# First full version of the fused cross-attention adjacency and top-2 mixture-of-experts kernel in raw Bass: five hand-synchronised engine streams, split fp32r matmuls, lagged expert pipeline

A Trainium2 kernel in raw Bass, reviewed for correctness before it was run.

## The reference

~~~python
import numpy as np
import jax
import jax.numpy as jnp
def _softmax(x, axis=-1):
    return jax.nn.softmax(x, axis=axis)
def _gelu(x):
    return jax.nn.gelu(x, approximate=True)
def _silu(x):
    return jax.nn.silu(x)
def _sigmoid(x):
    return jax.nn.sigmoid(x)
def _layernorm(x, axis=-1, eps=1e-05):
    m = jnp.mean(x, axis=axis, keepdims=True)
    v = jnp.var(x, axis=axis, keepdims=True)
    return (x - m) / jnp.sqrt(v + eps)
def _scatter_add(tgt, idx, src, axis=0):
    return tgt.at[idx].add(src)
def _segment_sum(src, seg, n):
    return jax.ops.segment_sum(src, seg, n)
kernel_name = 'mk_xattn_ffn_d1_seqx_r8_5e5ba4'
def setup_inputs(seed: int=0):
    np.random.seed(seed)
    _w = jnp.asarray
    def _rec_inputs():
        import jax
        import jax.numpy as jnp
        _rk = jax.random.key(seed)
        x = 0.5 + 0.2887 * jax.random.normal(jax.random.fold_in(_rk, 1), (4, 256, 256), jnp.float32)
        _lenS = 256 - jax.random.randint(jax.random.fold_in(_rk, 7), (4,), 0, max(1, 256 // 4) + 1, jnp.int32)
        _lenS2 = 256 - jax.random.randint(jax.random.fold_in(_rk, 8), (4,), 0, max(1, 256 // 4) + 1, jnp.int32)
        _ctx_512P = jax.random.normal(jax.random.fold_in(_rk, 11), (4, 16, 64), jnp.float32)
        _ctx_512c = jax.random.dirichlet(jax.random.fold_in(_rk, 511), 0.3 * jnp.ones((16,), jnp.float32), (4, 256))
        _ctx_512t = jnp.einsum('bsk,bkd->bsd', _ctx_512c, _ctx_512P)
        _ctx_512t = _ctx_512t * jax.lax.rsqrt(jnp.mean(jnp.square(_ctx_512t)) + 1e-12) * 0.953939
        ctx_512 = -0.000392918 + 0.999932 * (_ctx_512t + 0.3 * jax.random.normal(jax.random.fold_in(_rk, 611), (4, 256, 64), jnp.float32))
        return (x, ctx_512)
    x, ctx_512 = _rec_inputs()
    def _L0_xattn_setup():
        import jax, jax.numpy as jnp
        import numpy as np
        B, N, D = (16, 256, 64)
        H = 4
        TOP_K_RATIO = 0.3
        key = jax.random.key(seed)
        k1, k2, k3, k4 = jax.random.split(key, 4)
        h = jax.random.normal(k1, (B, N, D), dtype=jnp.float32)
        adj_raw = jax.random.uniform(k2, (B, N, N), dtype=jnp.float32)
        lim = 1.0 / np.sqrt(D)
        Wq = jax.random.uniform(k3, (D, D), minval=-lim, maxval=lim, dtype=jnp.float32)
        Wk = jax.random.uniform(k4, (D, D), minval=-lim, maxval=lim, dtype=jnp.float32)
        gamma_raw = jnp.float32(-0.85)
        return {'h': h, 'adj_raw': adj_raw, 'Wq': Wq, 'Wk': Wk, 'gamma_raw': gamma_raw}
    _L0_xattn_all = _L0_xattn_setup()
    _L0_xattn_in = {k: v for k, v in _L0_xattn_all.items() if k in ('Wq', 'Wk', 'gamma_raw')}
    del _L0_xattn_all
    def _L0_ffn_setup():
        import jax, jax.numpy as jnp
        import numpy as np
        NUM_EXPERTS = 8
        HIDDEN = 256
        INTER = 256
        TOP_K = 2
        key = jax.random.key(seed)
        ks = jax.random.split(key, 7)
        hidden_states = jax.random.normal(ks[0], (4, 256, HIDDEN), dtype=jnp.float32)
        gate_w = jax.random.normal(ks[1], (HIDDEN, NUM_EXPERTS), dtype=jnp.float32) * 0.02
        fc1_w = jax.random.normal(ks[2], (NUM_EXPERTS, HIDDEN, INTER), dtype=jnp.float32) * 0.02
        fc1_b = jnp.zeros((NUM_EXPERTS, INTER), dtype=jnp.float32)
        fc2_w = jax.random.normal(ks[3], (NUM_EXPERTS, INTER, HIDDEN), dtype=jnp.float32) * 0.02
        fc2_b = jnp.zeros((NUM_EXPERTS, HIDDEN), dtype=jnp.float32)
        alpha = jax.random.normal(ks[4], (NUM_EXPERTS,), dtype=jnp.float32)
        return {'hidden_states': hidden_states, 'gate_w': gate_w, 'fc1_w': fc1_w, 'fc1_b': fc1_b, 'fc2_w': fc2_w, 'fc2_b': fc2_b, 'alpha': alpha}
    _L0_ffn_all = _L0_ffn_setup()
    _L0_ffn_in = {k: v for k, v in _L0_ffn_all.items() if k in ('gate_w', 'fc1_w', 'fc1_b', 'fc2_w', 'fc2_b', 'alpha')}
    del _L0_ffn_all
    return {'x': x, 'ctx_512': ctx_512, 'L0_xattn_Wq': _L0_xattn_in['Wq'], 'L0_xattn_Wk': _L0_xattn_in['Wk'], 'L0_xattn_gamma_raw': _L0_xattn_in['gamma_raw'], 'L0_ffn_gate_w': _L0_ffn_in['gate_w'], 'L0_ffn_fc1_w': _L0_ffn_in['fc1_w'], 'L0_ffn_fc1_b': _L0_ffn_in['fc1_b'], 'L0_ffn_fc2_w': _L0_ffn_in['fc2_w'], 'L0_ffn_fc2_b': _L0_ffn_in['fc2_b'], 'L0_ffn_alpha': _L0_ffn_in['alpha']}
def reference(x, ctx_512, L0_xattn_Wq, L0_xattn_Wk, L0_xattn_gamma_raw, L0_ffn_gate_w, L0_ffn_fc1_w, L0_ffn_fc1_b, L0_ffn_fc2_w, L0_ffn_fc2_b, L0_ffn_alpha):
    import jax
    import jax.numpy as jnp
    def _L0_xattn_ref(h, adj_raw, Wq, Wk, gamma_raw):
        import jax, jax.numpy as jnp
        import numpy as np
        B, N, D = (16, 256, 64)
        H = 4
        TOP_K_RATIO = 0.3
        b, n, dm = h.shape
        d = dm // H
        Q = (h @ Wq.T).reshape(b, n, H, d).transpose(0, 2, 1, 3)
        K = (h @ Wk.T).reshape(b, n, H, d).transpose(0, 2, 1, 3)
        sim = jnp.einsum('bhnd,bhmd->bnm', Q, K) / (jnp.sqrt(jnp.float32(d)) * H)
        k = max(1, int(n * TOP_K_RATIO))
        topk_vals = jax.lax.top_k(sim, k)[0]
        threshold = topk_vals[:, :, -1:]
        sparse_mask = (sim >= threshold).astype(sim.dtype)
        A_learned = jax.nn.sigmoid(sim) * sparse_mask
        A_learned = (A_learned + jnp.swapaxes(A_learned, -1, -2)) * 0.5
        gamma = jax.nn.sigmoid(gamma_raw)
        return (1.0 - gamma) * adj_raw + gamma * A_learned
    def _L0_ffn_ref(hidden_states, gate_w, fc1_w, fc1_b, fc2_w, fc2_b, alpha):
        import jax, jax.numpy as jnp
        import numpy as np
        NUM_EXPERTS = 8
        HIDDEN = 256
        INTER = 256
        TOP_K = 2
        B, S, H = hidden_states.shape
        x = hidden_states.reshape(-1, H)
        probs = jax.nn.softmax(x @ gate_w, axis=-1)
        gate_score, gate_idx = jax.lax.top_k(probs, TOP_K)
        gate_score = gate_score / jnp.sum(gate_score, axis=-1, keepdims=True)
        onehot = jax.nn.one_hot(gate_idx, NUM_EXPERTS, dtype=x.dtype)
        combine = jnp.einsum('tk,tke->te', gate_score, onehot) * alpha[None, :]
        h = jnp.einsum('th,ehi->eti', x, fc1_w) + fc1_b[:, None, :]
        h = jax.nn.gelu(h, approximate=False)
        y = jnp.einsum('eti,eih->eth', h, fc2_w) + fc2_b[:, None, :]
        out = jnp.einsum('eth,te->th', y, combine)
        return out.reshape(B, S, H)
    x = x + _L0_xattn_ref(ctx_512, _layernorm(x, axis=-1), L0_xattn_Wq, L0_xattn_Wk, L0_xattn_gamma_raw)
    x = x + _L0_ffn_ref(_layernorm(x, axis=-1), L0_ffn_gate_w, L0_ffn_fc1_w, L0_ffn_fc1_b, L0_ffn_fc2_w, L0_ffn_fc2_b, L0_ffn_alpha)
    return x
_drawn_inputs = setup_inputs
def setup_inputs(seed=0):
    import zlib
    import numpy as np
    out = dict(_drawn_inputs(seed))
    spreads = {'L0_ffn_fc1_b': (0.0, 0.66), 'L0_ffn_fc2_b': (0.0, 0.1)}
    factors = {}
    for name, (base, spread) in spreads.items():
        noise = np.random.default_rng([zlib.crc32(name.encode()), seed]).standard_normal(out[name].shape)
        drawn = base * np.exp(spread * noise) if base else spread * noise
        out[name] = jnp.asarray(drawn.astype(out[name].dtype))
    for name, factor in factors.items():
        out[name] = (out[name] * factor).astype(out[name].dtype)
    return out
~~~

## The kernel

A first version; none has passed the check yet.

The kernel computes both residual blocks in one launch. It forms the similarity as ctx·(WqᵀWk)·ctxᵀ, finds the 76th largest value per row with ten max/match_replace rounds, adds the masked half and its transpose to the normalised input, then runs eight experts per batch with top-2 weights. Expert matmuls use float32r high and low parts to keep near-fp32 accuracy. While one batch runs its experts, the search, mask, residual and normalisation of the next batch are spread over the steps, and the down projection trails the up projection by two steps.

~~~python
from contextlib import ExitStack
import concourse.bass as bass
from concourse import mybir
P = 128
ALU = mybir.AluOpType
ACT = mybir.ActivationFunctionType
F32 = mybir.dt.float32
F32R = mybir.dt.float32r
U32 = mybir.dt.uint32
TOP_K_RATIO = 0.3
HEADS = 4
LN_EPS = 1e-5
REPLACED = -3.0e38
MASK_STEP, XN_STEP = 6, 7
LAG = 2
def xattn_moe_program(nc, x, ctx_t, wq, wk, gamma, gate_w, w1, b1, w2, b2, alpha, identity, iota, out):
    HID = x.shape[2]
    D, TOKENS = ctx_t.shape
    EXPERTS = w1.shape[1]
    N = HID
    BATCHES = TOKENS // N
    TILES = N // P
    CH = HID // P
    STEPS = BATCHES * EXPERTS
    SIM_SCALE = 1.0 / ((D // HEADS) ** 0.5 * HEADS)
    TOP_K = max(1, int(N * TOP_K_RATIO))
    ROUNDS = (TOP_K + 7) // 8
    LAST = (TOP_K - 1) % 8
    with ExitStack() as ctx:
        def sb(name, shape, dt=F32):
            return ctx.enter_context(nc.sbuf_tensor(name, shape, dt))
        def bank(name):
            return ctx.enter_context(nc.psum_tensor(name, [P, 512], F32))
        def sem(name):
            return ctx.enter_context(nc.semaphore(name))
        ctx_sb = sb("ctx_sb", [D, TOKENS])
        wq_sb = sb("wq_sb", [D, D])
        wk_sb = sb("wk_sb", [D, D])
        x_sb = sb("x_sb", [P, BATCHES, TILES, HID])
        gamma_sb = sb("gamma_sb", [P, 1])
        alpha_sb = sb("alpha_sb", [P, EXPERTS])
        gate_sb = sb("gate_sb", [P, CH, EXPERTS])
        w1_sb = sb("w1_sb", [P, EXPERTS, CH, HID])
        w2_sb = sb("w2_sb", [P, EXPERTS, CH, HID])
        b1_sb = sb("b1_sb", [P, EXPERTS, CH])
        b2_sb = sb("b2_sb", [EXPERTS, HID])
        ident_sb = sb("ident_sb", [P, P])
        iota_sb = sb("iota_sb", [P, EXPERTS])
        gate_hi = sb("gate_hi", [P, CH, EXPERTS], F32R)
        gate_lo = sb("gate_lo", [P, CH, EXPERTS], F32R)
        w1_hi = sb("w1_hi", [P, EXPERTS, CH, HID], F32R)
        w1_lo = sb("w1_lo", [P, EXPERTS, CH, HID], F32R)
        w2_hi = sb("w2_hi", [P, EXPERTS, CH, HID], F32R)
        w2_lo = sb("w2_lo", [P, EXPERTS, CH, HID], F32R)
        m_sb = sb("m_sb", [D, D])
        u_sb = sb("u_sb", [D, TOKENS])
        sim = sb("sim", [P, BATCHES, TILES, N])
        left = sb("left", [P, TILES, N])
        top8 = sb("top8", [P, TILES, 8])
        half = sb("half", [P, BATCHES, TILES, N])
        gam = sb("gam", [P, 4])
        stats = sb("stats", [P, TILES, 6])
        mv1 = sb("mv1", [P, BATCHES, TILES, 2])
        veps1 = sb("veps1", [P, BATCHES, TILES])
        rstd1 = sb("rstd1", [P, BATCHES, TILES])
        mul1 = sb("mul1", [P, BATCHES, TILES])
        add1 = sb("add1", [P, BATCHES, TILES])
        stats2 = sb("stats2", [P, TILES, 6])
        mv2 = sb("mv2", [P, BATCHES, TILES, 2])
        veps2 = sb("veps2", [P, BATCHES, TILES])
        rstd2 = sb("rstd2", [P, BATCHES, TILES])
        neg_half = sb("neg_half", [P, TILES])
        x1 = sb("x1", [P, BATCHES, TILES, HID])
        xn = sb("xn", [P, TILES, HID])
        xt_hi = sb("xt_hi", [P, 2, CH, N], F32R)
        xt_lo = sb("xt_lo", [P, 2, CH, N], F32R)
        logits = sb("logits", [P, TILES, EXPERTS])
        best = sb("best", [P, TILES, 8])
        best_at = sb("best_at", [P, TILES, 8], U32)
        best_f = sb("best_f", [P, TILES, 2])
        gap = sb("gap", [P, TILES])
        gap_th = sb("gap_th", [P, TILES])
        score = sb("score", [P, 2, TILES])
        pick = sb("pick", [P, 2, TILES, EXPERTS])
        comb = sb("comb", [P, BATCHES, TILES, EXPERTS])
        comb_t = sb("comb_t", [EXPERTS, TILES, P])
        h_act = sb("h_act", [P, 2, CH, N])
        h_hi = sb("h_hi", [P, LAG + 1, CH, N], F32R)
        h_lo = sb("h_lo", [P, LAG + 1, CH, N], F32R)
        acc = sb("acc", [P, 2, TILES, HID])
        p_h = [bank("p_h0"), bank("p_h1")]
        p_y = [bank("p_y0"), bank("p_y1")]
        p_s = bank("p_s")
        p_a = bank("p_a")
        p_x = bank("p_x")
        p_g = bank("p_g")
        def tiled(b):
            return b[:, :].rearrange("p (t n) -> p t n", t=TILES)
        attn_in = sem("attn_in")
        x_in = [sem(f"x_in{b}") for b in range(BATCHES)]
        small_in = sem("small_in")
        w1_in = [sem(f"w1_in{e}") for e in range(EXPERTS)]
        w2_in = [sem(f"w2_in{e}") for e in range(EXPERTS)]
        out_done = sem("out_done")
        m_ready = sem("m_ready")
        m_copied = sem("m_copied")
        u_ready = sem("u_ready")
        u_copied = sem("u_copied")
        sim_ready = sem("sim_ready")
        sim_copied = sem("sim_copied")
        gam_th = sem("gam_th")
        gam_ready = sem("gam_ready")
        sig_th = sem("sig_th")
        sig_ready = sem("sig_ready")
        search = sem("search")
        masked = sem("masked")
        masked_t = sem("masked_t")
        ln1_stats = sem("ln1_stats")
        ln1_agg = sem("ln1_agg")
        ln1_veps = sem("ln1_veps")
        ln1_rstd = sem("ln1_rstd")
        ln1_mul = sem("ln1_mul")
        base_ready = sem("base_ready")
        base_sum = sem("base_sum")
        x1_ready = sem("x1_ready")
        ln2_stats = sem("ln2_stats")
        ln2_agg = sem("ln2_agg")
        ln2_veps = sem("ln2_veps")
        ln2_rstd = sem("ln2_rstd")
        xn_ready = sem("xn_ready")
        xn_t = sem("xn_t")
        xt_hi_ready = sem("xt_hi_ready")
        xt_lo_ready = sem("xt_lo_ready")
        gate_hi_ready = sem("gate_hi_ready")
        gate_lo_ready = sem("gate_lo_ready")
        logits_ready = sem("logits_ready")
        gating = sem("gating")
        gap_ready = sem("gap_ready")
        gap_th_ready = sem("gap_th_ready")
        comb_ready = sem("comb_ready")
        comb_tr = sem("comb_tr")
        comb_t_ready = sem("comb_t_ready")
        b2_ready = sem("b2_ready")
        acc_init = sem("acc_init")
        const_set = sem("const_set")
        w1_hi_ready = sem("w1_hi_ready")
        w1_lo_ready = sem("w1_lo_ready")
        w2_hi_ready = sem("w2_hi_ready")
        w2_lo_ready = sem("w2_lo_ready")
        h_ready = sem("h_ready")
        h_act_ready = sem("h_act_ready")
        h_hi_ready = sem("h_hi_ready")
        h_lo_ready = sem("h_lo_ready")
        y_ready = sem("y_ready")
        y_added = sem("y_added")
        block = ctx.enter_context(nc.Block())
        @block.sync
        def _(sp):
            sp.dma_start(wq_sb[:], wq).then_inc(attn_in, 16)
            sp.dma_start(wk_sb[:], wk).then_inc(attn_in, 16)
            sp.dma_start(ctx_sb[:], ctx_t).then_inc(attn_in, 16)
            sp.dma_start(x_sb[:, 0], x[:, 0:TILES]).then_inc(x_in[0], 16)
            for dst, src in ((gamma_sb, gamma), (ident_sb, identity), (gate_sb, gate_w), (iota_sb, iota),
                             (alpha_sb, alpha), (b1_sb, b1), (b2_sb, b2)):
                sp.dma_start(dst[:], src).then_inc(small_in, 16)
            for e in range(EXPERTS):
                sp.dma_start(w1_sb[:, e], w1[:, e]).then_inc(w1_in[e], 16)
                sp.dma_start(w2_sb[:, e], w2[:, e]).then_inc(w2_in[e], 16)
                if e == 1:
                    for b in range(1, BATCHES):
                        sp.dma_start(x_sb[:, b], x[:, b * TILES:(b + 1) * TILES]).then_inc(x_in[b], 16)
            for b in range(BATCHES):
                sp.wait_ge(y_added, (b + 1) * EXPERTS)
                sp.dma_start(out[:, b * TILES:(b + 1) * TILES], acc[:, b % 2]).then_inc(out_done, 16)
            sp.wait_ge(out_done, 16 * BATCHES)
        SMALL_IN = 16 * 7
        @block.tensor
        def _(pe):
            def similarities():
                pe.wait_ge(attn_in, 48)
                nc.tensor.matmul(p_g[0:D, 0:D], wq_sb[:], wk_sb[:], start=True, stop=True).then_inc(m_ready, 1)
                pe.wait_ge(m_copied, 1)
                for b in range(BATCHES):
                    dst = (p_a, p_x, p_y[0], p_y[1])[b]
                    nc.tensor.matmul(dst[0:D, 0:N], m_sb[:], ctx_sb[:, b * N:(b + 1) * N], start=True,
                                     stop=True).then_inc(u_ready, 1)
                    if b == 0:
                        sim_of(0)
                for b in range(1, BATCHES):
                    sim_of(b)
            def sim_of(b):
                pe.wait_ge(u_copied, b + 1)
                dst = tiled((p_s, p_h[0], p_h[1], p_g)[b])
                for t in range(TILES):
                    n0 = b * N + t * P
                    last = nc.tensor.matmul(dst[:, t, :], u_sb[:, n0:n0 + P], ctx_sb[:, b * N:(b + 1) * N],
                                            start=True, stop=True)
                last.then_inc(sim_ready, 1)
            def transpose_masked(b):
                pe.wait_ge(masked, b + 1)
                if b == 0:
                    pe.wait_ge(small_in, SMALL_IN)
                    pe.wait_ge(u_copied, BATCHES)
                else:
                    pe.wait_ge(acc_init, b)
                for t in range(TILES):
                    for r in range(TILES):
                        last = nc.tensor.transpose(tiled(p_a)[:, t, r * P:(r + 1) * P],
                                                   half[:, b, r, t * P:(t + 1) * P], ident_sb[:])
                last.then_inc(masked_t, 1)
            def transpose_xn(b):
                pe.wait_ge(xn_ready, b + 1)
                if b >= 1:
                    pe.wait_ge(xt_lo_ready, b)
                for k in range(CH):
                    for t in range(TILES):
                        last = nc.tensor.transpose(tiled(p_x)[:, k, t * P:(t + 1) * P],
                                                   xn[:, t, k * P:(k + 1) * P], ident_sb[:])
                last.then_inc(xn_t, 1)
            def gate(b):
                if b == 0:
                    pe.wait_ge(gate_lo_ready, 1)
                    pe.wait_ge(sim_copied, BATCHES)
                else:
                    pe.wait_ge(comb_t_ready, b)
                for t in range(TILES):
                    dst = p_g[:, t * EXPERTS:(t + 1) * EXPERTS]
                    pairs = [(xh, g, k) for k in range(CH) for xh in (xt_hi, xt_lo) for g in (gate_hi, gate_lo)]
                    for n, (xh, g, k) in enumerate(pairs):
                        last = nc.tensor.matmul(dst, xh[:, b % 2, k, t * P:(t + 1) * P], g[:, k, :],
                                                start=n == 0, stop=n == len(pairs) - 1)
                last.then_inc(logits_ready, 1)
            def transpose_comb(b):
                pe.wait_ge(comb_ready, b + 1)
                for t in range(TILES):
                    last = nc.tensor.transpose(p_g[0:EXPERTS, 64 + t * P:64 + (t + 1) * P], comb[:, b, t, :],
                                               ident_sb[:])
                last.then_inc(comb_tr, 1)
            def bias_sums(b):
                pe.wait_ge(comb_t_ready, b + 1)
                pe.wait_ge(x1_ready, b + 1)
                for t in range(TILES):
                    last = nc.tensor.matmul(tiled(p_a)[:, t, :], comb_t[:, t, :], b2_sb[:], start=True, stop=True)
                last.then_inc(b2_ready, 1)
            def up(s):
                b, e = divmod(s, EXPERTS)
                if e == 0:
                    pe.wait_ge(xt_lo_ready, b + 1)
                if b == 0:
                    pe.wait_ge(w1_lo_ready, e + 1)
                if s >= 2:
                    pe.wait_ge(h_act_ready, s - 1)
                else:
                    pe.wait_ge(sim_copied, BATCHES)
                for c in range(CH):
                    dst = tiled(p_h[s % 2])[:, c, :]
                    trio = [(w, v, k) for w, v in ((w1_hi, xt_hi), (w1_lo, xt_hi), (w1_hi, xt_lo)) for k in range(CH)]
                    for n, (w, v, k) in enumerate(trio):
                        last = nc.tensor.matmul(dst, w[:, e, k, c * P:(c + 1) * P], v[:, b % 2, k, :],
                                                start=n == 0, stop=n == len(trio) - 1)
                last.then_inc(h_ready, 1)
            def down(s):
                b, e = divmod(s, EXPERTS)
                pe.wait_ge(h_lo_ready, s + 1)
                if b == 0:
                    pe.wait_ge(w2_lo_ready, e + 1)
                if s >= 2:
                    pe.wait_ge(y_added, s - 1)
                else:
                    pe.wait_ge(u_copied, BATCHES)
                for t in range(TILES):
                    dst = tiled(p_y[s % 2])[:, t, :]
                    trio = [(v, w, k) for v, w in ((h_hi, w2_hi), (h_hi, w2_lo), (h_lo, w2_hi)) for k in range(CH)]
                    for n, (v, w, k) in enumerate(trio):
                        last = nc.tensor.matmul(dst, v[:, s % (LAG + 1), k, t * P:(t + 1) * P], w[:, e, k, :],
                                                start=n == 0, stop=n == len(trio) - 1)
                last.then_inc(y_ready, 1)
            similarities()
            transpose_masked(0)
            transpose_xn(0)
            for s in range(STEPS + LAG):
                b, e = divmod(s, EXPERTS)
                if s < STEPS:
                    if e == 0:
                        pe.wait_ge(xt_lo_ready, b + 1)
                        gate(b)
                    up(s)
                if s < STEPS and e == 1:
                    transpose_comb(b)
                if s >= LAG:
                    down(s - LAG)
                if s < STEPS and e == 1:
                    bias_sums(b)
                if e == MASK_STEP and b + 1 < BATCHES:
                    transpose_masked(b + 1)
                if e == XN_STEP and b + 1 < BATCHES:
                    transpose_xn(b + 1)
        @block.scalar
        def _(act):
            def sim_copy(b):
                act.wait_ge(sim_ready, b + 1)
                nc.scalar.activation(sim[:, b], tiled((p_s, p_h[0], p_h[1], p_g)[b]), ACT.Copy).then_inc(sim_copied, 1)
            def u_copy(b):
                act.wait_ge(u_ready, b + 1)
                nc.scalar.activation(u_sb[:, b * N:(b + 1) * N], (p_a, p_x, p_y[0], p_y[1])[b][0:D, 0:N], ACT.Copy,
                                     scale=SIM_SCALE).then_inc(u_copied, 1)
            def sigmoid(b):
                act.wait_ge(sim_copied, b + 1)
                nc.scalar.activation(half[:, b], sim[:, b], ACT.Tanh, scale=0.5).then_inc(sig_th, 1)
                act.wait_ge(sig_th, b + 1)
                if b == 0:
                    act.wait_ge(gam_ready, 1)
                nc.scalar.activation(half[:, b], half[:, b], ACT.Identity, scale=gam[:, 1:2],
                                     bias=gam[:, 1:2]).then_inc(sig_ready, 1)
            def weight_hi(e, dst, src, arrived, ready):
                act.wait_ge(arrived[e], 16)
                nc.scalar.activation(dst[:, e], src[:, e], ACT.Copy).then_inc(ready, 1)
            def xt_hi_of(b):
                act.wait_ge(xn_t, b + 1)
                if b >= 2:
                    act.wait_ge(h_ready, (b - 1) * EXPERTS)
                nc.scalar.activation(xt_hi[:, b % 2], tiled(p_x), ACT.Copy).then_inc(xt_hi_ready, 1)
            def gelu(s):
                b, e = divmod(s, EXPERTS)
                act.wait_ge(h_ready, s + 1)
                if s >= 2:
                    act.wait_ge(h_lo_ready, s - 1)
                for c in range(CH):
                    last = nc.scalar.activation(h_act[:, s % 2, c], tiled(p_h[s % 2])[:, c, :], ACT.Gelu,
                                                bias=b1_sb[:, e, c:c + 1])
                last.then_inc(h_act_ready, 1)
            def hidden_hi(s):
                act.wait_ge(h_act_ready, s + 1)
                if s > LAG:
                    act.wait_ge(y_ready, s - LAG)
                nc.scalar.activation(h_hi[:, s % (LAG + 1)], h_act[:, s % 2], ACT.Copy).then_inc(h_hi_ready, 1)
            act.wait_ge(m_ready, 1)
            nc.scalar.activation(m_sb[:], p_g[0:D, 0:D], ACT.Copy).then_inc(m_copied, 1)
            u_copy(0)
            sim_copy(0)
            for b in range(1, BATCHES):
                u_copy(b)
            act.wait_ge(small_in, SMALL_IN)
            nc.scalar.activation(gam[:, 0:1], gamma_sb[:], ACT.Tanh, scale=0.5).then_inc(gam_th, 1)
            nc.scalar.activation(gate_hi[:], gate_sb[:], ACT.Copy).then_inc(gate_hi_ready, 1)
            for b in range(1, BATCHES):
                sim_copy(b)
            sigmoid(0)
            for e in range(EXPERTS):
                weight_hi(e, w1_hi, w1_sb, w1_in, w1_hi_ready)
                weight_hi(e, w2_hi, w2_sb, w2_in, w2_hi_ready)
            for b in range(1, BATCHES):
                sigmoid(b)
            xt_hi_of(0)
            for s in range(STEPS):
                b, e = divmod(s, EXPERTS)
                gelu(s)
                hidden_hi(s)
                if e == 0:
                    act.wait_ge(gap_ready, b + 1)
                    nc.scalar.activation(gap_th[:], gap[:], ACT.Tanh, scale=0.5).then_inc(gap_th_ready, 1)
                if e == XN_STEP and b + 1 < BATCHES:
                    xt_hi_of(b + 1)
        @block.gpsimd
        def _(pool):
            def rstd(mv, veps, rs, b, agg, veps_ready, ready):
                pool.wait_ge(agg, b + 1)
                nc.gpsimd.tensor_scalar(veps[:, b, :], mv[:, b, :, 1], LN_EPS, 1.0, ALU.add, ALU.mult).then_inc(
                    veps_ready, 1)
                pool.wait_ge(veps_ready, b + 1)
                nc.gpsimd.tensor_tensor(rs[:, b, :], veps[:, b, :], neg_half[:], ALU.pow).then_inc(ready, 1)
            def weight_lo(e, dst, raw, hi, hi_ready, ready):
                pool.wait_ge(hi_ready, e + 1)
                nc.gpsimd.tensor_tensor(dst[:, e], raw[:, e], hi[:, e], ALU.subtract).then_inc(ready, 1)
            def base(b):
                pool.wait_ge(ln1_mul, b + 1)
                for t in range(TILES):
                    last = nc.gpsimd.tensor_scalar(x_sb[:, b, t], x_sb[:, b, t], mul1[:, b, t:t + 1],
                                                   add1[:, b, t:t + 1], ALU.mult, ALU.add)
                last.then_inc(base_ready, 1)
            def add_masked(b):
                pool.wait_ge(masked, b + 1)
                pool.wait_ge(base_ready, b + 1)
                nc.gpsimd.tensor_tensor(x_sb[:, b], x_sb[:, b], half[:, b], ALU.add).then_inc(base_sum, 1)
            nc.gpsimd.memset(neg_half[:], -0.5).then_inc(const_set, 1)
            pool.wait_ge(const_set, 1)
            rstd(mv1, veps1, rstd1, 0, ln1_agg, ln1_veps, ln1_rstd)
            pool.wait_ge(gate_hi_ready, 1)
            nc.gpsimd.tensor_tensor(gate_lo[:], gate_sb[:], gate_hi[:], ALU.subtract).then_inc(gate_lo_ready, 1)
            base(0)
            for e in range(2):
                weight_lo(e, w1_lo, w1_sb, w1_hi, w1_hi_ready, w1_lo_ready)
                weight_lo(e, w2_lo, w2_sb, w2_hi, w2_hi_ready, w2_lo_ready)
            for b in range(1, BATCHES):
                rstd(mv1, veps1, rstd1, b, ln1_agg, ln1_veps, ln1_rstd)
            add_masked(0)
            for e in range(2, 4):
                weight_lo(e, w1_lo, w1_sb, w1_hi, w1_hi_ready, w1_lo_ready)
                weight_lo(e, w2_lo, w2_sb, w2_hi, w2_hi_ready, w2_lo_ready)
            rstd(mv2, veps2, rstd2, 0, ln2_agg, ln2_veps, ln2_rstd)
            for s in range(STEPS):
                b, e = divmod(s, EXPERTS)
                if b == 0 and e >= 4:
                    weight_lo(e, w1_lo, w1_sb, w1_hi, w1_hi_ready, w1_lo_ready)
                    weight_lo(e, w2_lo, w2_sb, w2_hi, w2_hi_ready, w2_lo_ready)
                pool.wait_ge(h_hi_ready, s + 1)
                if s > LAG:
                    pool.wait_ge(y_ready, s - LAG)
                nc.gpsimd.tensor_tensor(h_lo[:, s % (LAG + 1)], h_act[:, s % 2], h_hi[:, s % (LAG + 1)],
                                        ALU.subtract).then_inc(h_lo_ready, 1)
                if b + 1 < BATCHES:
                    if e == 1:
                        base(b + 1)
                    if e == MASK_STEP:
                        add_masked(b + 1)
                    if e == XN_STEP:
                        rstd(mv2, veps2, rstd2, b + 1, ln2_agg, ln2_veps, ln2_rstd)
        @block.vector
        def _(dve):
            def ln1(b):
                dve.wait_ge(x_in[b], 16)
                if b:
                    dve.wait_ge(ln1_agg, b)
                for t in range(TILES):
                    last = nc.vector.bn_stats(stats[:, t, :], x_sb[:, b, t])
                last.then_inc(ln1_stats, 1)
                dve.wait_ge(ln1_stats, b + 1)
                for t in range(TILES):
                    last = nc.vector.bn_aggr(mv1[:, b, t, :], stats[:, t, :])
                last.then_inc(ln1_agg, 1)
            def ln1_affine(b):
                dve.wait_ge(ln1_rstd, b + 1)
                nc.vector.tensor_scalar(mul1[:, b, :], rstd1[:, b, :], gam[:, 2:3], 1.0, ALU.mult, ALU.add)
                nc.vector.scalar_tensor_tensor(add1[:, b, :], mv1[:, b, :, 0], gam[:, 3:4], rstd1[:, b, :], ALU.mult,
                                               ALU.mult).then_inc(ln1_mul, 1)
            def gamma_terms():
                dve.wait_ge(gam_th, 1)
                nc.vector.tensor_scalar(gam[:, 1:2], gam[:, 0:1], 0.125, 0.125, ALU.mult, ALU.add)
                nc.vector.tensor_scalar(gam[:, 2:3], gam[:, 0:1], -0.5, 0.5, ALU.mult, ALU.add)
                nc.vector.tensor_scalar(gam[:, 3:4], gam[:, 0:1], 0.5, -0.5, ALU.mult, ALU.add).then_inc(gam_ready, 1)
                dve.wait_ge(gam_ready, 1)
            searched = [0]
            def search_rounds(b, rounds):
                for r in rounds:
                    for t in range(TILES):
                        if r > 0:
                            dve.wait_ge(search, searched[0] - TILES + 1)
                        elif b > 0:
                            dve.wait_ge(masked, b)
                        src = sim[:, b, t] if r == 0 else left[:, t]
                        nc.vector.max(top8[:, t], src).then_inc(search, 1)
                        searched[0] += 1
                    if r == ROUNDS - 1:
                        return
                    for t in range(TILES):
                        dve.wait_ge(search, searched[0] - TILES + 1)
                        src = sim[:, b, t] if r == 0 else left[:, t]
                        nc.vector.match_replace(left[:, t], top8[:, t], src, REPLACED).then_inc(search, 1)
                        searched[0] += 1
            def mask(b):
                dve.wait_ge(search, searched[0])
                dve.wait_ge(sig_ready, b + 1)
                for t in range(TILES):
                    last = nc.vector.scalar_tensor_tensor(half[:, b, t], sim[:, b, t], top8[:, t, LAST:LAST + 1],
                                                          half[:, b, t], ALU.is_ge, ALU.mult)
                last.then_inc(masked, 1)
            def residual(b):
                dve.wait_ge(masked_t, b + 1)
                dve.wait_ge(base_sum, b + 1)
                nc.vector.tensor_tensor(x1[:, b], x_sb[:, b], tiled(p_a), ALU.add).then_inc(x1_ready, 1)
                dve.wait_ge(x1_ready, b + 1)
                for t in range(TILES):
                    last = nc.vector.bn_stats(stats2[:, t, :], x1[:, b, t])
                last.then_inc(ln2_stats, 1)
                dve.wait_ge(ln2_stats, b + 1)
                for t in range(TILES):
                    last = nc.vector.bn_aggr(mv2[:, b, t, :], stats2[:, t, :])
                last.then_inc(ln2_agg, 1)
            def normalise(b):
                dve.wait_ge(ln2_rstd, b + 1)
                if b:
                    dve.wait_ge(xn_t, b)
                for t in range(TILES):
                    last = nc.vector.tensor_scalar(xn[:, t], x1[:, b, t], mv2[:, b, t, 0:1], rstd2[:, b, t:t + 1],
                                                   ALU.subtract, ALU.mult)
                last.then_inc(xn_ready, 1)
            def xt_lo_of(b):
                dve.wait_ge(xt_hi_ready, b + 1)
                if b >= 2:
                    dve.wait_ge(h_ready, (b - 1) * EXPERTS)
                nc.vector.tensor_tensor(xt_lo[:, b % 2], tiled(p_x), xt_hi[:, b % 2], ALU.subtract).then_inc(
                    xt_lo_ready, 1)
            gated = [0]
            def step(ins):
                gated[0] += 1
                ins.then_inc(gating, 1)
            def settle():
                dve.wait_ge(gating, gated[0])
            def top2(b):
                dve.wait_ge(logits_ready, b + 1)
                step(nc.vector.tensor_copy(logits[:], p_g[:, 0:TILES * EXPERTS].rearrange("p (t e) -> p t e", t=TILES)))
                settle()
                for t in range(TILES):
                    step(nc.vector.max(best[:, t], logits[:, t]))
                settle()
                nc.vector.tensor_tensor(gap[:], best[:, :, 0], best[:, :, 1], ALU.subtract).then_inc(gap_ready, 1)
                for t in range(TILES):
                    step(nc.vector.max_index(best_at[:, t], best[:, t], logits[:, t]))
                settle()
                step(nc.vector.tensor_copy(best_f[:], best_at[:, :, 0:2]))
                dve.wait_ge(gap_th_ready, b + 1)
                step(nc.vector.tensor_scalar(score[:, 0], gap_th[:], 0.5, 0.5, ALU.mult, ALU.add))
                step(nc.vector.tensor_scalar(score[:, 1], gap_th[:], -0.5, 0.5, ALU.mult, ALU.add))
                settle()
                for j in range(2):
                    for t in range(TILES):
                        step(nc.vector.tensor_scalar(pick[:, j, t], iota_sb[:], best_f[:, t, j:j + 1],
                                                     score[:, j, t:t + 1], ALU.is_equal, ALU.mult))
                settle()
                step(nc.vector.tensor_tensor(pick[:, 0], pick[:, 0], pick[:, 1], ALU.add))
                settle()
                for t in range(TILES):
                    last = nc.vector.tensor_tensor(comb[:, b, t], pick[:, 0, t], alpha_sb[:], ALU.mult)
                last.then_inc(comb_ready, 1)
            def comb_copy(b):
                dve.wait_ge(comb_tr, b + 1)
                nc.vector.tensor_copy(comb_t[:], p_g[0:EXPERTS, 64:64 + N].rearrange("e (t p) -> e t p", t=TILES)
                                      ).then_inc(comb_t_ready, 1)
            def start_acc(b):
                dve.wait_ge(b2_ready, b + 1)
                if b >= 2:
                    dve.wait_ge(out_done, 16 * (b - 1))
                nc.vector.tensor_tensor(acc[:, b % 2], x1[:, b], tiled(p_a), ALU.add).then_inc(acc_init, 1)
                dve.wait_ge(acc_init, b + 1)
            def add_expert(s):
                b, e = divmod(s, EXPERTS)
                dve.wait_ge(y_ready, s + 1)
                if e:
                    dve.wait_ge(y_added, s)
                for t in range(TILES):
                    last = nc.vector.scalar_tensor_tensor(acc[:, b % 2, t], tiled(p_y[s % 2])[:, t, :],
                                                          comb[:, b, t, e:e + 1], acc[:, b % 2, t], ALU.mult, ALU.add)
                last.then_inc(y_added, 1)
            CUT = [0, 2, 4, 6, 8, 10, 10, 10, 10]
            dve.wait_ge(sim_copied, 1)
            search_rounds(0, range(0, 2))
            gamma_terms()
            ln1(0)
            search_rounds(0, range(2, 6))
            ln1_affine(0)
            search_rounds(0, range(6, ROUNDS))
            mask(0)
            for b in range(1, BATCHES):
                ln1(b)
            residual(0)
            for b in range(1, BATCHES):
                ln1_affine(b)
            normalise(0)
            xt_lo_of(0)
            for s in range(STEPS + LAG):
                b, e = divmod(s, EXPERTS)
                nxt = b + 1
                if e == 0 and b < BATCHES:
                    top2(b)
                if e == 1 and b < BATCHES:
                    comb_copy(b)
                if s >= LAG:
                    if (s - LAG) % EXPERTS == 0:
                        start_acc((s - LAG) // EXPERTS)
                    add_expert(s - LAG)
                if nxt < BATCHES:
                    if e == 0:
                        dve.wait_ge(sim_copied, nxt + 1)
                    if CUT[e] < CUT[e + 1]:
                        search_rounds(nxt, range(CUT[e], CUT[e + 1]))
                    if e == MASK_STEP - 1:
                        mask(nxt)
                    if e == MASK_STEP:
                        residual(nxt)
                    if e == XN_STEP:
                        normalise(nxt)
                        xt_lo_of(nxt)
def kernel(x, ctx_512, L0_xattn_Wq, L0_xattn_Wk, L0_xattn_gamma_raw, L0_ffn_gate_w, L0_ffn_fc1_w, L0_ffn_fc1_b,
           L0_ffn_fc2_w, L0_ffn_fc2_b, L0_ffn_alpha):
    import numpy as np
    import concourse.bacc as bacc
    from concourse.bass_utils import run_bass_kernel_spmd
    B, S, H = x.shape
    T = B * S // P
    E = L0_ffn_fc1_w.shape[0]
    C = H // P
    def rows(w):
        return np.asarray(w).reshape(E, C, P, -1).transpose(2, 0, 1, 3)
    arrays = {
        "x": np.asarray(x).reshape(T, P, H).transpose(1, 0, 2),
        "ctx_t": np.asarray(ctx_512).reshape(B * S, -1).T,
        "wq": np.asarray(L0_xattn_Wq),
        "wk": np.asarray(L0_xattn_Wk),
        "gamma": np.broadcast_to(np.asarray(L0_xattn_gamma_raw).reshape(1, 1), (P, 1)),
        "gate_w": np.asarray(L0_ffn_gate_w).reshape(C, P, E).transpose(1, 0, 2),
        "w1": rows(L0_ffn_fc1_w),
        "b1": np.asarray(L0_ffn_fc1_b).reshape(E, C, P).transpose(2, 0, 1),
        "w2": rows(L0_ffn_fc2_w),
        "b2": np.asarray(L0_ffn_fc2_b),
        "alpha": np.broadcast_to(np.asarray(L0_ffn_alpha)[None, :], (P, E)),
        "identity": np.eye(P, dtype=np.float32),
        "iota": np.broadcast_to(np.arange(E, dtype=np.float32)[None, :], (P, E)),
    }
    arrays = {k: np.ascontiguousarray(v) for k, v in arrays.items()}
    nc = bacc.Bacc("TRN2", target_bir_lowering=False, num_devices=1)
    aps = {k: nc.dram_tensor(k, v.shape, mybir.dt.from_np(v.dtype), kind="ExternalInput").ap()
           for k, v in arrays.items()}
    out = nc.dram_tensor("out", (P, T, H), F32, kind="ExternalOutput").ap()
    xattn_moe_program(nc, out=out, **aps)
    result = run_bass_kernel_spmd(nc, [arrays], core_ids=[0]).results[0]["out"]
    return np.ascontiguousarray(np.asarray(result).transpose(1, 0, 2)).reshape(B, S, H)
~~~

## The check

The check is the build for the chip, then a run in the instruction-level simulator with its race detector on. The run must end, and the outputs must be finite and agree with the reference within bounds. The ways it can end:

A. it passes
B. a data race: two accesses to the same memory (SBUF, PSUM or DRAM) that nothing orders, a PSUM bank conflict among them
C. a semaphore race: a wait that different increments can meet, or an increment or clear that is not ordered with a wait and can change what the wait sees
D. deadlock or hang: instructions wait on each other for ever, whether the build finds the cycle, the simulator stops, or the run times out
E. NaN or inf turns up in an output or on the way
F. wrong values: finite, but they differ from the reference by more than the check allows
G. a read of memory that was never written or still holds another tile's data, or an access out of bounds
H. the build refuses the kernel: no space, an operand or instruction that the hardware rules do not allow, or a check of the builder such as low-precision accumulation
I. the chip stops the program with an error

## The review, before the run

**Space.** The large SBUF tensors total about 172 KiB per partition, under the roughly 208 KiB available. Eight `[P, 512]` F32 tensors take exactly eight PSUM banks. Semaphores number under one hundred.

**PSUM reuse, closed.**
- `p_g` holds M, then sim 3, then logits, then the transposed weights. `m_copied`, `sim_copied >= 4`, `comb_ready` and `comb_t_ready` order these.
- `p_a` alternates masked transpose and bias sums under `x1_ready` and `acc_init`.
- `p_x` is protected by `xt_lo_ready`, which follows the ScalarE read.
- `p_h[s % 2]` waits `h_act_ready >= s - 1`, and `p_y[s % 2]` waits `y_added >= s - 1`. Both name the read two steps back.
- Groups sharing a bank run one after another, so clearing written-bits harms no open sum.

**SBUF rings, closed.** `h_act` has two slots, and `gelu(s)` waits `h_lo_ready >= s - 1`. `h_hi` and `h_lo` have three slots, and their writers wait `y_ready >= s - 2`, which is `down(s - 3)`. `xt_hi` and `xt_lo` wait `h_ready >= (b - 1) * 8`. `xn` waits `xn_t`.

**VectorE dependences on itself.** In the search, after two max calls the first replace waits for 1 and the second for 2; the next round waits for 3 and 4. `top8` reuse across batches waits on `masked`. `settle()` covers the routing chain. `stats2` reuse is covered through `ln2_rstd`. Constants reach VectorE through `gam_th`, after ScalarE waited `small_in`.

**Deadlock.** At step 8b, `top2(b)` needs `gap_th_ready`. That needs `gelu(8b)` and `hidden_hi(8b)`, hence `down(8b-3)`, which PE issued at index 8b-1. The step-6 and step-7 chains for the next batch also resolve. Pool's late `weight_lo(4..7)` precedes the `up` that needs it. No cycle found.

**Values.** Rounds: 76 = 9·8 + 4, so `LAST = 3` is right. The tanh forms of gamma, sigmoid and the two-way softmax check algebraically. Transpose blocks, weight layouts and bias partitions agree with the reference. The fp32r split leaves errors far below typical top-k gaps.

**Input DMA semaphores.** `x_in[b]`, `w1_in[e]` and `w2_in[e]` each count one transfer. `attn_in` (48) and `small_in` (112) are waited only at their full totals. All are sound.

**Output DMA semaphore, the doubtful place.** All four stores increment one semaphore: `sp.dma_start(out[...], acc[:, b % 2]).then_inc(out_done, 16)`. SP waits only on `y_added` between stores, never on `out_done`.

VectorE waits on partial totals in `start_acc`: `dve.wait_ge(out_done, 16 * (b - 1))`. For b = 2 this is 16, meant to say that store 0 has finished reading `acc[:, 0]`.

Store 1 is issued once `y_added` reaches 16, after `add_expert(15)` at VectorE index 17. The wait stands at index 18. Store 1 can therefore be in flight, or finished, when the wait is evaluated, and nothing makes it start after store 0 completes. Sixteen counts can come from store 0, store 1 or a mixture.

For b = 3 the threshold is 32, with stores 0, 1 and 2 possibly contributing. The Trainium skill, "DMA: Bandwidth & Descriptors", says two in-flight DMAs sharing a semaphore can satisfy an earlier threshold early, and asks for one semaphore per in-flight slot.

Eight expert steps normally separate the stores, so simulated values would be correct. That distance is timing, not ordering. One semaphore per `acc` slot would close it, since store b is issued only after `start_acc(b)` has waited for store b-2. If the detector treats one queue's stores as completing in order, this suspicion vanishes. The same gap might instead be reported as an unordered overwrite of `acc`.

**Build risks.** GpSimd `ALU.pow` in `tensor_tensor`, and mixed F32/F32R operands on GpSimd, are the least usual instructions. Nothing shown forbids them.

The place deserving least trust is `out_done`.

Chances: A 0.29, B 0.07, C 0.48, D 0.02, E 0.01, F 0.04, G 0.01, H 0.07, I 0.01.

Forecast: C

## The result

The version failed with a semaphore race.

~~~text
SemaphoreRace: DVE (I-2154) waits for semaphore $122 out_done >= 16, which can be met by SP (I-83) (incremented it to 16) and also by SP (I-85) (incremented it to 32): on hardware the wait may pass after either.
~~~

## The repair

A later version passed the same check. Against the failing version:

~~~diff
--- before.py
+++ after.py
@@ -101,7 +101,7 @@
         small_in = sem("small_in")
         w1_in = [sem(f"w1_in{e}") for e in range(EXPERTS)]
         w2_in = [sem(f"w2_in{e}") for e in range(EXPERTS)]
-        out_done = sem("out_done")
+        out_done = [sem(f"out_done{b}") for b in range(BATCHES)]
         m_ready = sem("m_ready")
         m_copied = sem("m_copied")
         u_ready = sem("u_ready")
@@ -171,8 +171,9 @@
                         sp.dma_start(x_sb[:, b], x[:, b * TILES:(b + 1) * TILES]).then_inc(x_in[b], 16)
             for b in range(BATCHES):
                 sp.wait_ge(y_added, (b + 1) * EXPERTS)
-                sp.dma_start(out[:, b * TILES:(b + 1) * TILES], acc[:, b % 2]).then_inc(out_done, 16)
-            sp.wait_ge(out_done, 16 * BATCHES)
+                sp.dma_start(out[:, b * TILES:(b + 1) * TILES], acc[:, b % 2]).then_inc(out_done[b], 16)
+            for b in range(BATCHES):
+                sp.wait_ge(out_done[b], 16)
         SMALL_IN = 16 * 7
         @block.tensor
         def _(pe):
@@ -529,7 +530,7 @@
             def start_acc(b):
                 dve.wait_ge(b2_ready, b + 1)
                 if b >= 2:
-                    dve.wait_ge(out_done, 16 * (b - 1))
+                    dve.wait_ge(out_done[b - 2], 16)
                 nc.vector.tensor_tensor(acc[:, b % 2], x1[:, b], tiled(p_a), ALU.add).then_inc(acc_init, 1)
                 dve.wait_ge(acc_init, b + 1)
             def add_expert(s):
~~~

## Why

**The fault.** All four output stores count on one semaphore, and VectorE reads a partial total of it as the completion of one particular store.

SP issues the stores in a loop: `sp.wait_ge(y_added, (b + 1) * EXPERTS)`, then `sp.dma_start(out[:, b * TILES:(b + 1) * TILES], acc[:, b % 2]).then_inc(out_done, 16)`. `out_done` is not waited on until the loop has ended. Store 1 therefore depends on `y_added`, not on store 0 being finished.

VectorE uses the count in `start_acc`: `dve.wait_ge(out_done, 16 * (b - 1))`. For b = 2 that is 16, intended to mean that store 0 has read `acc[:, 0]` and the slot may be overwritten.

**The order of events.**
- `start_acc(2)` runs at s = LAG + 16 = 18.
- At s = 17 VectorE runs `add_expert(15)`, which brings `y_added` to 16 and releases store 1.
- Store 1 can therefore be in flight, or complete, before the wait at s = 18 is evaluated.
- Stores 0 and 1 each add 16, and no line orders the completion of the first before that of the second.

The message states this. DVE waits for 16, which one SP instruction meets by raising the count to 16 and another meets by raising it to 32. I-83 and I-85 are, by inference from those two values, stores 0 and 1. The message gives no source lines.

By the same arithmetic the b = 3 wait is faulty too. It asks for 32 at s = 26, while store 2 is released by `add_expert(23)` at s = 25. The run reported only the first wait, so the second is read from the code.

**The repair.** `out_done` becomes one semaphore per batch, store b increments `out_done[b]`, and `start_acc` waits with `dve.wait_ge(out_done[b - 2], 16)`. Each semaphore then has a single incrementer, and 16 is its full total, so the wait can only mean that store b-2 is complete. This cures the fault: the overwrite of `acc[:, b % 2]` is now ordered after the store that reads the slot.

The new loop of `sp.wait_ge(out_done[b], 16)` at the end follows from the change of type. The old final wait, `sp.wait_ge(out_done, 16 * BATCHES)`, asked for the full total of 64 and was sound. The diff has no unrelated lines. Since the later version passed with only these changes, no other part of the failing version needed repair to pass this check.

**A smaller form, not run.** One semaphore per `acc` slot should also do. Store 2 is issued only after `y_added` reaches 24, and the last eight of those adds follow `start_acc(2)` in VectorE order. Store 2's increment therefore cannot meet the wait for store 0.

**Not settled.** The run does not show that `acc` was ever overwritten early, nor that any output value was wrong. The failing run gave a semaphore race, not a numerical difference.

## On a chip

A chip could do harm here: if some DMA engines finish their part of store 1 while another is still behind on store 0, the count can reach 16 before store 0 is complete and VectorE may overwrite parts of `acc[:, 0]` that store 0 has not yet read, so batch 0's output can get wrong rows. The Trainium skill, "DMA: Bandwidth & Descriptors", says that the engines finish independently and that two transfers in flight on one semaphore can satisfy a threshold early. Store 0 is released about eight expert steps before store 1, so a bad outcome looks unlikely, but that is an inference from the code and no chip run is shown.

## The review in hindsight

The forecast was right and named the cause, the waiting line and the threshold. The deciding step was to place both sides in code order: store 1 is released by `add_expert(15)` at index 17, and "The wait stands at index 18". From that it concluded that "Sixteen counts can come from store 0, store 1 or a mixture", which is the substance of the tool's message.

The review also separated this semaphore from the input ones, where `attn_in` and `small_in` are waited only at full totals and `x_in`, `w1_in` and `w2_in` count one transfer each. It did not accept the eight-step distance as ordering.

It kept 0.29 for a pass, and named one condition under which its suspicion would vanish: "If the detector treats one queue's stores as completing in order". The run shows that the detector does not. The fix it suggested, one semaphore per `acc` slot, is coarser than the repair that passed and remains not run. No real flaw is visible in the argument.

## What to carry to other kernels

When several DMAs increment one semaphore, list every increment that can be issued before each wait is evaluated. A wait for less than the total of that list does not by itself identify which transfer has finished, even when one engine issued them all in order. For a buffer ring drained by DMA, give each slot or each transfer its own semaphore, and check that the next increment on it cannot be issued until the wait has passed. The wait for the full total at the end of this kernel is different: it cannot pass until all four stores have counted in full.
